# Late batches' normalised transposes and V projections moved into the two lead-in steps of the attention pipeline

A Trainium2 kernel in raw Bass, reviewed for correctness before it was run.

## The reference

~~~python
import numpy as np
import jax
import jax.numpy as jnp
def _softmax(x, axis=-1):
    return jax.nn.softmax(x, axis=axis)
def _gelu(x):
    return jax.nn.gelu(x, approximate=True)
def _silu(x):
    return jax.nn.silu(x)
def _sigmoid(x):
    return jax.nn.sigmoid(x)
def _layernorm(x, axis=-1, eps=1e-05):
    m = jnp.mean(x, axis=axis, keepdims=True)
    v = jnp.var(x, axis=axis, keepdims=True)
    return (x - m) / jnp.sqrt(v + eps)
def _scatter_add(tgt, idx, src, axis=0):
    return tgt.at[idx].add(src)
def _segment_sum(src, seg, n):
    return jax.ops.segment_sum(src, seg, n)
kernel_name = 'mk_sandwich_d1_jaxref_r8_e9c993'
def setup_inputs(seed: int=0):
    np.random.seed(seed)
    _w = jnp.asarray
    def _L0_attn_setup():
        import jax, jax.numpy as jnp
        import numpy as np
        B, T, C = (2, 256, 128)
        LAT = 32
        N_HEAD = 16
        HEAD_DIM = C // N_HEAD
        SCALE = 1.0 / np.sqrt(HEAD_DIM).astype(np.float32)
        key = jax.random.key(seed)
        ks = jax.random.split(key, 9)
        s_in = 0.02
        return {'x': jax.random.normal(ks[0], (B, T, C), dtype=jnp.float32), 'wq_lat': jax.random.normal(ks[1], (C, LAT), dtype=jnp.float32) * s_in, 'wk_lat': jax.random.normal(ks[2], (C, LAT), dtype=jnp.float32) * s_in, 'wv_lat': jax.random.normal(ks[3], (C, LAT), dtype=jnp.float32) * s_in, 'wq_heads': jax.random.normal(ks[4], (LAT, C), dtype=jnp.float32) * s_in, 'wk_heads': jax.random.normal(ks[5], (LAT, C), dtype=jnp.float32) * s_in, 'wv_heads': jax.random.normal(ks[6], (LAT, C), dtype=jnp.float32) * s_in, 'w_proj': jax.random.normal(ks[7], (C, C), dtype=jnp.float32) * s_in, 'b_proj': jnp.zeros((C,), dtype=jnp.float32)}
    _L0_attn_in = _L0_attn_setup()
    def _L0_ffn_setup():
        import jax, jax.numpy as jnp
        import numpy as np
        D = 128
        E = 12
        HS = 2 * D
        HR = 3 * D
        TAU = 1.5
        def _geglu(h):
            a, g = jnp.split(h, 2, axis=-1)
            return a * jax.nn.gelu(g, approximate=False)
        key = jax.random.key(seed)
        ks = jax.random.split(key, 12)
        def xavier(k, shape):
            fan_in, fan_out = (shape[-2], shape[-1])
            lim = jnp.sqrt(6.0 / (fan_in + fan_out))
            return jax.random.uniform(k, shape, jnp.float32, -lim, lim)
        x = jax.random.normal(ks[0], (2, 128, D), jnp.float32)
        Ws1 = xavier(ks[1], (D, 2 * HS))
        bs1 = jnp.zeros((2 * HS,), jnp.float32)
        Ws2 = xavier(ks[2], (HS, D))
        bs2 = jnp.zeros((D,), jnp.float32)
        We1 = xavier(ks[3], (E, D, 2 * HR))
        be1 = jnp.zeros((E, 2 * HR), jnp.float32)
        We2 = xavier(ks[4], (E, HR, D))
        be2 = jnp.zeros((E, D), jnp.float32)
        Wr = xavier(ks[5], (D, E))
        br = jnp.zeros((E,), jnp.float32)
        return {'x': x, 'Ws1': Ws1, 'bs1': bs1, 'Ws2': Ws2, 'bs2': bs2, 'We1': We1, 'be1': be1, 'We2': We2, 'be2': be2, 'Wr': Wr, 'br': br}
    _L0_ffn_in = _L0_ffn_setup()
    _d = {'L0_attn_x': _L0_attn_in['x'], 'L0_attn_wq_lat': _L0_attn_in['wq_lat'], 'L0_attn_wk_lat': _L0_attn_in['wk_lat'], 'L0_attn_wv_lat': _L0_attn_in['wv_lat'], 'L0_attn_wq_heads': _L0_attn_in['wq_heads'], 'L0_attn_wk_heads': _L0_attn_in['wk_heads'], 'L0_attn_wv_heads': _L0_attn_in['wv_heads'], 'L0_attn_w_proj': _L0_attn_in['w_proj'], 'L0_attn_b_proj': _L0_attn_in['b_proj'], 'L0_ffn_Ws1': _L0_ffn_in['Ws1'], 'L0_ffn_bs1': _L0_ffn_in['bs1'], 'L0_ffn_Ws2': _L0_ffn_in['Ws2'], 'L0_ffn_bs2': _L0_ffn_in['bs2'], 'L0_ffn_We1': _L0_ffn_in['We1'], 'L0_ffn_be1': _L0_ffn_in['be1'], 'L0_ffn_We2': _L0_ffn_in['We2'], 'L0_ffn_be2': _L0_ffn_in['be2'], 'L0_ffn_Wr': _L0_ffn_in['Wr'], 'L0_ffn_br': _L0_ffn_in['br']}
    _x0 = _d['L0_attn_x']
    _d['L0_attn_x'] = jax.random.normal(jax.random.fold_in(jax.random.key(seed), 1), (16, 512, 128), dtype=_x0.dtype)
    del _x0
    return _d
def reference(L0_attn_x, L0_attn_wq_lat, L0_attn_wk_lat, L0_attn_wv_lat, L0_attn_wq_heads, L0_attn_wk_heads, L0_attn_wv_heads, L0_attn_w_proj, L0_attn_b_proj, L0_ffn_Ws1, L0_ffn_bs1, L0_ffn_Ws2, L0_ffn_bs2, L0_ffn_We1, L0_ffn_be1, L0_ffn_We2, L0_ffn_be2, L0_ffn_Wr, L0_ffn_br):
    def _L0_attn_ref(x, wq_lat, wk_lat, wv_lat, wq_heads, wk_heads, wv_heads, w_proj, b_proj):
        import jax, jax.numpy as jnp
        import numpy as np
        B, T, C = (2, 256, 128)
        LAT = 32
        N_HEAD = 16
        HEAD_DIM = C // N_HEAD
        SCALE = 1.0 / np.sqrt(HEAD_DIM).astype(np.float32)
        Bx, Tx, Cx = x.shape
        q = x @ wq_lat @ wq_heads
        k = x @ wk_lat @ wk_heads
        v = x @ wv_lat @ wv_heads
        q = q.reshape(Bx, Tx, N_HEAD, HEAD_DIM).transpose(0, 2, 1, 3)
        k = k.reshape(Bx, Tx, N_HEAD, HEAD_DIM).transpose(0, 2, 1, 3)
        v = v.reshape(Bx, Tx, N_HEAD, HEAD_DIM).transpose(0, 2, 1, 3)
        att = jnp.einsum('bhqd,bhkd->bhqk', q, k) * SCALE
        causal = jnp.tril(jnp.ones((Tx, Tx), dtype=bool))
        att = jnp.where(causal[None, None], att, -jnp.inf)
        att = jax.nn.softmax(att, axis=-1)
        y = jnp.einsum('bhqk,bhkd->bhqd', att, v)
        y = y.transpose(0, 2, 1, 3).reshape(Bx, Tx, Cx)
        return y @ w_proj + b_proj
    def _L0_ffn_ref(x, Ws1, bs1, Ws2, bs2, We1, be1, We2, be2, Wr, br):
        import jax, jax.numpy as jnp
        import numpy as np
        D = 128
        E = 12
        HS = 2 * D
        HR = 3 * D
        TAU = 1.5
        def _geglu(h):
            a, g = jnp.split(h, 2, axis=-1)
            return a * jax.nn.gelu(g, approximate=False)
        B, T, Dm = x.shape
        xf = x.reshape(-1, Dm)
        ys = _geglu(xf @ Ws1 + bs1) @ Ws2 + bs2
        logits = (xf @ Wr + br) / TAU
        top_val, top_idx = jax.lax.top_k(logits, 2)
        top_w = jax.nn.softmax(top_val, axis=-1)
        onehot = jax.nn.one_hot(top_idx, E, dtype=x.dtype)
        w = jnp.einsum('nke,nk->ne', onehot, top_w)
        h = jnp.einsum('nd,edh->enh', xf, We1) + be1[:, None, :]
        act = _geglu(h)
        yE = jnp.einsum('enh,ehd->end', act, We2) + be2[:, None, :]
        yr = jnp.einsum('end,ne->nd', yE, w)
        return (ys + yr).reshape(B, T, Dm)
    x = L0_attn_x
    x = x + _layernorm(_L0_attn_ref(_layernorm(x, axis=-1), L0_attn_wq_lat, L0_attn_wk_lat, L0_attn_wv_lat, L0_attn_wq_heads, L0_attn_wk_heads, L0_attn_wv_heads, L0_attn_w_proj, L0_attn_b_proj), axis=-1)
    x = x + _layernorm(_L0_ffn_ref(_layernorm(x, axis=-1), L0_ffn_Ws1, L0_ffn_bs1, L0_ffn_Ws2, L0_ffn_bs2, L0_ffn_We1, L0_ffn_be1, L0_ffn_We2, L0_ffn_be2, L0_ffn_Wr, L0_ffn_br), axis=-1)
    return x
_drawn_inputs = setup_inputs
def setup_inputs(seed=0):
    import zlib
    import numpy as np
    out = dict(_drawn_inputs(seed))
    spreads = {'L0_attn_b_proj': (0.0, 0.1),
     'L0_ffn_bs1': (0.0, 0.1),
     'L0_ffn_bs2': (0.0, 0.1),
     'L0_ffn_be1': (0.0, 0.1),
     'L0_ffn_be2': (0.0, 0.1),
     'L0_ffn_br': (0.0, 0.1)}
    factors = {'L0_attn_wq_lat': 8.0,
     'L0_attn_wk_lat': 8.0,
     'L0_attn_wv_lat': 4.041,
     'L0_attn_wq_heads': 8.0,
     'L0_attn_wk_heads': 8.0,
     'L0_attn_wv_heads': 3.88,
     'L0_attn_w_proj': 3.796}
    for name, (base, spread) in spreads.items():
        noise = np.random.default_rng([zlib.crc32(name.encode()), seed]).standard_normal(out[name].shape)
        drawn = base * np.exp(spread * noise) if base else spread * noise
        out[name] = jnp.asarray(drawn.astype(out[name].dtype))
    for name, factor in factors.items():
        out[name] = (out[name] * factor).astype(out[name].dtype)
    return out
~~~

## The kernel before

This version passed the check below.

Parts that the change does not touch are left out, as marked.

~~~python
from contextlib import ExitStack
import concourse.bass as bass
from concourse import mybir
ALU = mybir.AluOpType
ACT = mybir.ActivationFunctionType
AX = mybir.AxisListType.X
F32 = mybir.dt.float32
BF16 = mybir.dt.bfloat16
I32 = mybir.dt.int32
P = 128
B, T, C = 16, 512, 128
NT = T // P
TILES = B * NT
LAT, HEADS, HD = 32, 16, 8
QUADS = B * HEADS // 4
E, HS, HR = 12, 256, 384
TAU = 1.5
EPS = 1e-5
MASKED = -1e30
RT = 2 * P
ROUTED = -(-(2 * B * T // RT + E - 1) // 4) * 4
FAR = 16.0
HUGE = 3e38
ROW = C + 2
VALUES, PLACE, WEIGHT = slice(0, C), slice(C, C + 1), slice(C + 1, C + 2)
Q_SLOTS = (0, 0, 0, 1, 1, 2)
K_SLOTS = (2, 0, 1, 0, 1, 0)
SLOTS = len(Q_SLOTS)
QK_ROWS = HD * SLOTS
PARTS = tuple(16 * (Q_SLOTS.count(n) + K_SLOTS.count(n)) for n in range(3))
ROWS = P // 2
M_ROWS = slice(ROWS - 3, ROWS)
ROOM = B * T + RT
EXTRA = ROUTED - 2 * B * T // RT
BLANKS = (EXTRA + E) * RT // P
CHUNKS = HR // P
H_BANKS = 4
XS_BANKS = (4, 5)
YT_BANK, Y_BANK = 6, 7
PICK_STEPS, BOTH_STEP, PLACE_STEPS = 13, 12, 9
ROUTE_STEPS = PICK_STEPS + PLACE_STEPS
TABLE_STEPS = 14
# ... lines 43 to 48 left out
FIRST, LAST = -2, QUADS + 1
UNITS = 5
RING = 3
ITEMS = (("max", 0), ("exp", 0), ("max", 1), ("exp", 1), ("turn_back", 0), ("max_rows", 0),
         ("max", 2), ("exp", 2), ("max", 3), ("exp", 3), ("max", 4), ("exp", 4))
AHEAD = {"max": 2, "exp": 0, "max_rows": 1, "turn_back": -2}
EXTRA_ITEMS = {0: (("project", 0),), 1: (("project", 1),), 2: (("gap", 0),)}
DIAGONALS = (0, 2, 1, 3)
PV_BANKS = (6, 7)
PRODUCTS = {("exp", 0): (2, 3), ("exp", 2): (1, 0), ("exp", 3): (1, 1), ("exp", 4): (1, 2)}
LAST_READ = (0, 3, 0, 3, 2)
EARLY = 2
def items(gs):
    return ITEMS + EXTRA_ITEMS.get(gs % 4, ())
def projects(gs):
    return 0 <= gs and gs // 4 + EARLY < B
def present(kind, gs):
    if kind == "gap":
        return False
    if kind == "project":
        return projects(gs)
    return 0 <= gs + AHEAD[kind] < QUADS
def pair_at(gs, kind, n):
    return 2 * ((sum(len(items(k)) for k in range(FIRST, gs)) + items(gs).index((kind, n))) % RING)
ROOT_STEPS = 13
NEWTON = 3
ROOT_OPS = 3 + 3 * NEWTON
ROOT1_OPS = ROOT_OPS + 1
NEWTON_OPS = 4 * NEWTON
SEED_OPS = 4
def seed(dve, sem, done, y, v, half, var):
    dve.wait_ge(sem, done)
    dve.tensor_scalar(v, var, EPS, None, ALU.add).then_inc(sem, 1)
    dve.wait_ge(sem, done + 1)
    dve.tensor_scalar(half.bitcast(I32), v.bitcast(I32), 1, None, ALU.arith_shift_right).then_inc(sem, 1)
    dve.wait_ge(sem, done + 2)
    dve.tensor_scalar(y.bitcast(I32), half.bitcast(I32), -1.0, float(0x5F3759DF), ALU.mult, ALU.add).then_inc(sem, 1)
def newton(pool, passed, sem, done, y, v, t):
    for _ in range(NEWTON):
# ... lines 88 to 98 left out
def build(nc, a, out):
    with ExitStack() as ctx:
        def sb(name, shape, dt=F32):
            return ctx.enter_context(nc.sbuf_tensor(name, shape, dt))
        def sem(name):
            return ctx.enter_context(nc.semaphore(name))
# ... lines 105 to 145 left out
        R = 2 * NT
# ... lines 147 to 226 left out
        ps = ctx.enter_context(nc.psum_tensor("ps", [P, 8, 512], F32))
        qk_dram = nc.dram_tensor("qk_dram", [2, B * HEADS, QK_ROWS, T], BF16).ap()
        beT_dram = nc.dram_tensor("beT_dram", [E, P, 7], F32).ap()
        b2_dram = nc.dram_tensor("b2_dram", [3, 2, C], BF16).ap()
        xn2_dram = nc.dram_tensor("xn2_dram", [B * T, C], F32).ap()
        xs_dram = nc.dram_tensor("xs_dram", [E * ROOM + BLANKS * P, ROW], F32).ap()
        ys_dram = nc.dram_tensor("ys_dram", [(2 * TILES + BLANKS) * P, C], F32).ap()
        X_LOADS = ((0, 2), (2, 4), (4, 8), (8, 16))
# ... lines 235 to 272 left out
        STEPS = B + 8
        TABLE_AT = B + 5
# ... lines 275 to 300 left out
        PAIRS = B // 2
        def summed(n, t):
            return ps[:, 2 * (n % 4) + t // NT, t % NT * C:(t % NT + 1) * C]
        def pair_of(t, n):
            return t[:, R * n:R * n + R]
        def tiles4(t, b):
            return t[:, 4 * b:4 * b + 4, :] if isinstance(b, int) else t[:, bass.ds(4 * b, 4), :]
        GROUPS = tuple(last for _, last in X_LOADS)
        def rows_of_batch_ready(engine, b):
            engine.wait_ge(s_root1, ROOT1_OPS * (1 + sum(b >= last for last in GROUPS)))
            if b >= 2:
                engine.wait_ge(s_xT, b - 1)
        y_flat = y_sb[:].rearrange("p t c -> p (t c)")
        def load_x(engine, n):
            first, last = X_LOADS[n]
            engine.dma_start(x_sb[:, NT * first:NT * last, :],
                             a["L0_attn_x"][first:last].rearrange("b (t p) c -> p (b t) c", p=P)).then_inc(s_x[n], 16)
        def pad(engine, experts):
            engine.wait_ge(s_table, TABLE_STEPS)
            engine.wait_ge(s_zero, 16)
            for e in experts:
                row = engine.value_load(pad_row[0:1, e:e + 1], min_val=0, max_val=E * ROOM - RT)
                at = E * ROOM + (EXTRA + e) * RT
# ... lines 324 to 326 left out
        def _(sp):
# ... lines 328 to 341 left out
            for to, what in small_loads:
                sp.dma_start(to, what, allow_slow_non_contiguous=True).then_inc(s_w2, 16)
            def store_part(par, b, s, n, done):
                for j, copy in enumerate((Q_SLOTS, K_SLOTS)[s]):
# ... lines 346 to 348 left out
            def load_quad(slot, h):
                for rg in range(2):
                    for side in range(2):
                        sp.dma_start(qk[ROWS * rg:ROWS * rg + QK_ROWS, slot, side],
                                     qk_dram[side, bass.ds(4 * h + 2 * rg, 2)].rearrange("r k t -> k r t")).then_inc(s_qk[slot], 16)
            def store_late(heads_at, s, n):
                for j, copy in enumerate((Q_SLOTS, K_SLOTS)[s]):
# ... lines 356 to 363 left out
            store_first(0)
            sp.wait_ge(s_qkset, 1)
            sp.wait_ge(s_first_st[0], sum(PARTS))
            for h in range(3):
                load_quad(h, h)
# ... lines 369 to 372 left out
            for n in range(2):
                sp.dma_start(b2_dram[:, n].rearrange("n (p x) -> p n x", p=P), be_part[:, :, n:n + 1],
                             allow_slow_non_contiguous=True).then_inc(s_bew, 16)
            def step(gs, g):
                if gs == 1:
                    sp.wait_ge(s_bew, 32)
                    sp.dma_start(bias_rows[:], b2_dram).then_inc(s_w2, 16)
                if 0 <= gs and gs + 3 < QUADS:
                    if gs > 0:
                        wait_apart(sp, s_st, UNITS * g, s_passed)
                    if gs == 1:
                        sp.wait_ge(s_first_st[1], sum(PARTS))
                    elif gs % 4 == 1:
                        for n in range(3):
# ... lines 387 to 478 left out
        def _(pool):
# ... lines 480 to 502 left out
            pool.memset(v_cur[:, :, :, :, HD:HD + 1], 1.0)
            pool.wait_ge(s_ident, 1)
            chain(pool.affine_select(out=before[:], in_=before[:], compare_op=ALU.is_gt, fill=0.0, base=0,
                                     pattern=[[1, P]], channel_multiplier=-1))
            pool.tensor_copy(iota_f[:], iota_i[:])
            pool.affine_select(out=mask_q[:], in_=mask_q[:], compare_op=ALU.is_ge, fill=MASKED, base=0,
                               pattern=[[-1, P]], channel_multiplier=1)
            pool.tensor_copy(before_bf[:], before[:])
            pool.tensor_copy(ident_bf[:], ident[:]).then_inc(s_const, 1)
            chain(pool.memset(blank, 0.0))
            pool.tensor_copy(blank[:, :, PLACE], tag_i[:, 0:BLANKS].rearrange("p (r o) -> p r o", o=1)).then_inc(s_zset, 1)
            def mask(blocks, count):
                return pool.affine_select(out=blocks, in_=blocks, compare_op=ALU.is_ge, fill=0.0, base=0,
                                          pattern=[[0, count], [1, P]], channel_multiplier=-1)
            def split_maxima(gs, g):
                buf, done = gs % 2, 4 * (g + 2)
                part_at = [m_part[:, buf, :, k, :] for k in range(3)]
                neg, left = (t[:, buf].rearrange("p (r x) -> p r x", r=2) for t in (m_neg, m_rest))
                ge(pool, s_tm, g + 1)
# ... lines 522 to 529 left out
            def split_rows(gs, g, k):
# ... lines 531 to 542 left out
                elif what == 1:
                    if gs < 4:
                        pool.wait_ge(s_first_st[0], sum(PARTS))
                    else:
                        wait_apart(pool, s_parts[1], PARTS[1] // 4 * first, s_passed)
# ... lines 548 to 555 left out
            def step(gs, g):
                for n in range(UNITS):
                    if n == UNITS - 1 and present("max", gs):
                        split_maxima(gs, g)
                    if 0 <= gs < QUADS:
                        wait_apart(pool, s_exp, UNITS * g + n + 1, s_passed)
                        unit = pT[:, gs % 2, n]
                        if n in (0, 2):
                            masked = mask(unit.rearrange("p (k t) -> p k t", k=2)[:, :, 0:P], 2)
                        elif n in (1, 3):
                            mask(unit.rearrange("p (k t) -> p k t", k=2)[:, :, 0:P], 2)
                            masked = mask(unit.rearrange("p (k t) -> p k t", k=2)[:, :, 3 * P:], 2)
                        else:
                            masked = mask(unit.rearrange("p (i t) -> p i t", i=4)[:, :, 0:P], 4)
                        masked.then_inc(s_masked, 1)
                    if n in (1, 2) and projects(gs):
                        split_rows(gs, g, n - 1)
                if not 0 <= gs + 1 < QUADS:
                    return
                ge(pool, s_pv, NT * (g - 2))
                q = (gs + 1) % 4
                if isinstance(g, int):
                    first = 4 * ((g + 1) // 4)
                    src = v_all[:, first:first + 4, 32 * q:32 * q + 32]
                else:
                    src = v_all[:, bass.ds(g + 1 - q, 4), 32 * q:32 * q + 32]
                pool.tensor_copy(v_cur[:, q, :, :, 0:HD], src.rearrange("p t (h d) -> p t h d", d=HD)).then_inc(s_vcur, 1)
            pool.wait_ge(s_vsb, B)
            quad_steps(pool, step)
            def scatter(ns, n):
                if 0 <= ns - 7 < B:
                    par, b = (ns - 7) % 2, n - 7
                    pool.wait_ge(s_rowl[par], 16 * (b - par) + 32)
                    pool.wait_ge(s_tagged, n - 6)
                    wait_apart(pool, s_idx, n - 6, s_passed)
                    for t in range(NT):
                        for k in range(2):
                            at = bass.IndirectOffsetOnAxis(ap=idx_cur[:, par, k, t:t + 1], axis=0)
                            pool.indirect_dma_start(xs_dram, at, rows_cur[k][:, par, t, :], None).then_inc(s_scat[par], 16)
            skewed(pool, scatter)
            def expert_tile(ns, n):
                if ns < ROUTED:
                    pool.wait_ge(s_xs[ns % 4], 32 * (n // 4 + 1) if isinstance(n, int) else 8 * (n - ns % 4) + 32)
                    if ns >= 4:
                        wait_apart(pool, s_yst[ns % 2], 16 * (n - ns % 2) - 32, s_passed)
                    pool.tensor_copy(place_cur[:, ns % 4], xs[:, ns % 4, :, C]).then_inc(s_tag, 1)
                    pool.tensor_copy(weight_cur[:, ns % 4], xs[:, ns % 4, :, C + 1]).then_inc(s_tag, 1)
                if 0 <= ns - 2:
                    pool.wait_ge(s_tag, 2 * n - 2)
                    wait_apart(pool, s_yesb, n - 1, s_passed)
                    for h in range(2):
                        at = bass.IndirectOffsetOnAxis(ap=place_cur[:, (ns - 2) % 4, h:h + 1], axis=0)
                        pool.indirect_dma_start(ys_dram, at, ys[:, ns % 2, h, :], None).then_inc(s_yst[ns % 2], 16)
            expert_steps(pool, expert_tile)
            for n in range(PAIRS):
# ... lines 611 to 614 left out
        def _(act):
            for n in (0, 1):
                load_x(act, n)
            act.wait_ge(s_latT, 1)
            act.activation(latT[:], ps[0:LAT, 0, 0:3 * P].rearrange("p (n c) -> p n c", n=3), ACT.Copy).then_inc(s_latT_sb, 1)
            act.wait_ge(s_wmul, 1)
            act.activation(w_qkv[:, 0, :], ps[:, 1, 0:C], ACT.Copy, scale=float(HD) ** -0.5)
            act.activation(w_qkv[:, 1:3, :], ps[:, 1, C:3 * C].rearrange("p (n c) -> p n c", n=2), ACT.Copy).then_inc(s_wsb, 1)
            def keep_xT(b):
                act.wait_ge(s_xT, b + 1)
                act.activation(y_flat[:, T * b:T * b + T], ps[:, b % 2, :], ACT.Copy).then_inc(s_xT_sb, 1)
            def keep_v(b):
                act.wait_ge(s_vp, b + 1)
                act.activation(v_all[:, NT * b:NT * b + NT, :], ps[:, 6 + b % 2, :].rearrange("p (t c) -> p t c", c=C),
                               ACT.Copy).then_inc(s_vsb, 1)
            def first_parts(b):
                for s in range(2):
                    act.wait_ge(s_qkp0, 2 * b + s + 1)
                    act.activation(part[:, b, s, 0, :], ps[:, 2 + 2 * b + s, :], ACT.Copy).then_inc(s_first[b][0], 1)
            def second_parts(b):
                for s in range(2):
                    act.wait_ge(s_r0, 2 * b + s + 1)
                    act.activation(part[:, b, s, 1, :], rest[:, b, s, :], ACT.Copy).then_inc(s_first[b][1], 1)
            def normal_rows(b):
                rows_of_batch_ready(act, b)
                for t in range(NT // 2, NT):
                    at = NT * b + t
                    last = act.activation(xn[:, b % 2, t, :], x_sb[:, at, :], ACT.Identity, scale=rstd1[:, at:at + 1],
                                          bias=shift1[:, at:at + 1])
                last.then_inc(s_xn[1], 1)
            normal_rows(0)
            normal_rows(1)
            keep_xT(0)
            first_parts(0)
            normal_rows(2)
            keep_xT(1)
            second_parts(0)
            keep_v(0)
            first_parts(1)
            normal_rows(3)
            keep_xT(2)
            second_parts(1)
            keep_v(1)
            for b in range(3, B):
                if b + 1 < B:
                    normal_rows(b + 1)
                keep_xT(b)
                keep_v(b - 1)
            keep_v(B - 1)
            def copy_rows(gs, g, s):
                first = g - gs % 4
                bank = pair_at(gs, "project", s)
                act.wait_ge(s_qkp, first + 2 * s + 2)
                if gs >= 4:
                    act.wait_ge(s_split, 3 * first - 6 * (1 - s))
                    act.wait_ge(s_parts[0], PARTS[0] // 4 * first)
                else:
                    act.wait_ge(s_first_st[0], sum(PARTS))
                act.activation(rest[:, 0, s, :], ps[:, bank, :], ACT.Copy)
                act.activation(part[:, 0, s, 0, :], ps[:, bank, :], ACT.Copy).then_inc(s_p1, 2)
            def step(gs, g):
                for n in range(UNITS):
                    if 0 <= gs < QUADS:
                        act.wait_ge(s_st, UNITS * g + n + 1)
                        if gs == 0 and n == 0:
                            act.wait_ge(s_zero, 16)
                        if gs >= 2:
                            act.wait_ge(s_pv, NT * (g - 2) + LAST_READ[n] + 1)
                        bank = pair_at(gs, "exp", n)
                        act.activation(pT[:, gs % 2, n, :], ps[:, bank:bank + 2, :].rearrange("p a b -> p (a b)"),
                                       ACT.Exp).then_inc(s_exp, 1)
                    if n == 0 and 0 <= gs - 2 < QUADS:
                        act.wait_ge(s_pv, NT * (g - 1))
                        ge(act, s_tb, g - 3)
                        act.activation(outT[:, gs % 2, :], ps[:, PV_BANKS[gs % 2], :], ACT.Copy).then_inc(s_outT, 1)
                    if n == 1 and present("max_rows", gs):
                        act.wait_ge(s_tm, g + 2)
# ... lines 692 to 694 left out
                        act.activation(mT_sb[:, (gs + 1) % 2, :], ps[0:48, pair_at(gs, "max_rows", 0), 0:64].bitcast(BF16),
                                       ACT.Copy).then_inc(s_mT, 1)
                if gs % 4 < 2 and projects(gs):
                    copy_rows(gs, g, gs % 4)
# ... lines 699 to 703 left out
            def stage_y(ns, n):
                ge(act, s_yT, n - 1)
                act.activation(ycur[:, ns % 2], tiles4(y_sb, n), ACT.Copy).then_inc(s_ycur, 1)
            def shared(ns, n):
                if ns % 2 == 0 and 0 <= ns - 6 < B:
# ... lines 709 to 720 left out
                if 0 <= ns < B:
                    par = ns % 2
                    act.wait_ge(s_yT, n + 1)
                    ge(act, s_proj, n - 1)
                    act.activation(yT[:, par, :], ps[:, 0, :], ACT.Copy).then_inc(s_yTsb, 1)
                if 0 <= ns - 3 < B:
                    par = (ns - 3) % 2
                    act.wait_ge(s_xT2, n - 2)
                    ge(act, s_lg, n - 4)
                    act.activation(xT2[:, par, :], ps[:, 3, :], ACT.Copy)
                    act.activation(tiles4(kept_xT, n - 3), ps[:, 3, :].rearrange("p (t c) -> p t c", c=C), ACT.Copy).then_inc(s_xT2sb, 1)
                if 0 <= ns - 8 < B:
                    act.wait_ge(s_y2, n - 7)
                    act.activation(tiles4(ysum, n - 8), ps[:, 6, :].rearrange("p (t c) -> p t c", c=C), ACT.Copy).then_inc(s_ysum, 1)
                for j in range(2):
                    if j == 1 and ns + 1 < B:
# ... lines 737 to 753 left out
            act.activation(beT[:, :, 0:6], ps[:, 4, 0:6 * E].rearrange("p (e k) -> p e k", e=E), ACT.Copy)
            act.activation(beT[:, :, 6], ps[:, 4, 6 * E:7 * E], ACT.Copy).then_inc(s_beTsb, 1)
            stage_y(0, 0)
            skewed(act, shared)
            pad(act, range(1, E, 2))
            act.wait_ge(s_we, 16 * 2 * E)
            def copy_w1(ns, n):
                e = act.value_load(etile[0:1, bass.ds(n, 1)], min_val=0, max_val=E - 1)
                act.activation(w1_cur[:, ns % 2, :], we1[:, bass.ds(e * (2 * HR), 2 * HR)], ACT.Copy).then_inc(s_w1c, 1)
            def copy_xsT(ns, n):
                act.wait_ge(s_xsT, n + 1)
                act.activation(xsT[:, ns % 2, :], ps[:, XS_BANKS[ns % 2], 0:RT], ACT.Copy).then_inc(s_xsTsb, 1)
            def expert_tile(ns, n):
                if ns < ROUTED:
# ... lines 768 to 793 left out
        def _(pe):
            pe.wait_ge(s_ident, 1)
            pe.wait_ge(s_w, 6 * 16)
            for n in range(3):
                last = pe.transpose(ps[0:LAT, 0, n * P:(n + 1) * P], lat_in[:, n, :], ident[:])
            last.then_inc(s_latT, 1)
            pe.wait_ge(s_latT_sb, 1)
            for n in range(3):
                last = pe.matmul(ps[:, 1, n * C:(n + 1) * C], latT[:, n, :], heads_in[:, n, :], start=True, stop=True)
            last.then_inc(s_wmul, 1)
            pe.wait_ge(s_wsb, 1)
            def turn_xn(b):
                pe.wait_ge(s_xn[0], b + 1)
                pe.wait_ge(s_xn[1], b + 1)
                ge(pe, s_xT_sb, b - 1)
                for t in range(NT):
                    last = pe.transpose(ps[:, b % 2, t * P:(t + 1) * P], xn[:, b % 2, t, :], ident[:])
                last.then_inc(s_xT, 1)
            def first_qk(b):
                pe.wait_ge(s_xT_sb, b + 1)
                for s in range(2):
                    pe.matmul(ps[:, 2 + 2 * b + s, :], w_qkv[:, s, :], y_flat[:, T * b:T * b + T], start=True, stop=True).then_inc(s_qkp0, 1)
            def project_v(b):
                pe.wait_ge(s_xT_sb, b + 1)
                ge(pe, s_vsb, b - 1)
                for t in range(NT):
                    at = T * b + t * P
                    last = pe.matmul(ps[:, 6 + b % 2, t * C:(t + 1) * C], y_flat[:, at:at + P], w_qkv[:, 2, :], start=True, stop=True)
                last.then_inc(s_vp, 1)
            turn_xn(0)
            first_qk(0)
            turn_xn(1)
            project_v(0)
            first_qk(1)
            turn_xn(2)
            project_v(1)
            for b in range(3, B):
                turn_xn(b)
                project_v(b - 1)
            project_v(B - 1)
            pe.wait_ge(s_const, 1)
            pe.wait_ge(s_r0, 2 * EARLY)
            pe.wait_ge(s_vsb, B)
            def rows(i, part_of_q, lo, hi, slot, k):
                base = 64 * (i // 2)
                return qk[base:base + k, slot, part_of_q, i % 2, lo:hi]
            def wait_emptied(gs, g, at):
                back, n = 0, at - RING
                while gs - back >= FIRST:
                    if n < 0:
                        back += 1
                        n += len(items(gs - back))
                    elif not present(items(gs - back)[n][0], gs - back):
                        n -= RING
                    else:
# ... lines 849 to 856 left out
                if kind == "max":
                    pe.wait_ge(s_mxf, UNITS * quad + u + 1)
                elif kind == "exp":
                    pe.wait_ge(s_exp, UNITS * quad + u + 1)
                elif kind == "max_rows":
                    pe.wait_ge(s_mT, quad + 1)
                else:
                    pe.wait_ge(s_yq, quad + 1)
            def project(gs, g, s, bank):
                at = g - gs % 4 + EARLY * NT
                xT = (y_sb[:, at:at + NT] if isinstance(at, int) else y_sb[:, bass.ds(at, NT), :]).rearrange("p t c -> p (t c)")
                pe.matmul(ps[:, bank, :], w_qkv[:, s, :], xT, start=True, stop=True).then_inc(s_qkp, 2)
            def scores_by_query(gs, g, u, bank):
                slot = (gs + 2) % 4
# ... lines 871 to 911 left out
            def products(gs, g, kb):
# ... lines 913 to 917 left out
                if kb < 3:
                    pe.wait_ge(s_masked, UNITS * g + 3 + kb)
                for i in range(4):
                    rg, head = divmod(i, 2)
                    n, at = ((2 * head, 0), (2 * head + 1, 0), (4, 256 * head), (2 * head + 1, 384))[kb]
                    w = T - kb * P
                    last = pe.matmul(ps[32 * i:32 * i + 32, bank, kb * P:T], v_cur[:, slot, kb, i, :],
                                     pT[:, buf, n, 512 * rg + at:512 * rg + at + w], start=(kb == 0), stop=(kb == 3))
                last.then_inc(s_pv, 1)
            def step(gs, g):
                for at, (kind, n) in enumerate(items(gs)):
                    if present(kind, gs):
                        bank = pair_at(gs, kind, n)
                        wait_emptied(gs, g, at)
                        if kind == "max":
                            scores_by_query(gs, g, n, bank)
                        elif kind == "exp":
                            scores_by_key(gs, g, n, bank)
                        elif kind == "max_rows":
                            turn_maxima(gs, g, bank)
                        elif kind == "project":
                            project(gs, g, n, bank)
                        else:
                            turn_back(gs, g, bank)
                    if (kind, n) in PRODUCTS:
                        late, kb = PRODUCTS[kind, n]
                        if 0 <= gs - late < QUADS:
                            products(gs - late, g - late, kb)
            quad_steps(pe, step)
            pe.wait_ge(s_w2, 176)
            pe.wait_ge(s_yq, QUADS)
            pe.wait_ge(s_outT, QUADS)
            pe.transpose(ps[:, 4, 0:7 * E], be_rows[:], ident[0:7 * E, 0:7 * E]).then_inc(s_beT, 1)
            def bias(bank, n):
                row = bias_rows[:, n].rearrange("k (o c) -> k o c", o=1).broadcast_to([3, NT, C])
                pe.matmul(ps[:, bank, :], ones_bf[:], row, start=True, stop=False)
            def shared(ns, n):
# ... lines 955 to 987 left out
                for j in range(2):
                    if 0 <= ns - 7 < B:
                        xT = tiles4(kept_xT, n - 7).rearrange("p t c -> p (t c)")
                        ge(pe, s_gel, 2 * n + j - 14)
                        pe.matmul(ps[:, 4, :], ws1[:, HS + j * P:HS + (j + 1) * P], xT, start=True, stop=True).then_inc(s_hg, 1)
                        ge(pe, s_hid, 2 * n + j - 14)
                        pe.matmul(ps[:, 5, :], ws1[:, j * P:(j + 1) * P], xT, start=True, stop=True).then_inc(s_ha, 1)
                    if j == 0 and 0 <= ns < B:
                        par = ns % 2
# ... lines 997 to 1003 left out
                if ns % 2 == 1 and 0 <= ns - 5 < B:
                    pe.wait_ge(s_lgsb, n - 2 if ns - 3 < B else B)
                    pe.wait_ge(s_rt, ROUTE_STEPS // 2 * (n - 5) + BOTH_STEP)
                    to = ps[:, 7, NT * E:NT * E + R * E]
# ... lines 1008 to 1010 left out
                    earlier = counted.rearrange("p (o e) -> p o e", o=1).broadcast_to([P, R, E])
                    pe.matmul(to, all_bf[:], earlier, start=False, stop=True).then_inc(s_pref, 2)
                if ns == TABLE_AT:
                    tile_table()
            def tile_table():
                pe.wait_ge(s_rt, ROUTE_STEPS * B // 2)
                pe.matmul(ps[0:E, 7, 0:1], counted, all_bf[:, 0:1], start=True, stop=True)
                pe.matmul(ps[:, 7, 16:16 + E], all_bf[:], counted, start=True, stop=True).then_inc(s_tsum, 1)
                pe.wait_ge(s_table, 4)
                pe.matmul(ps[0:E, 3, 0:1], before[0:E, 0:E], small[0:E, 3:4], start=True, stop=False)
                pe.matmul(ps[0:E, 3, 0:1], ident[0:E, 0:E], small[0:E, 3:4], start=False, stop=True).then_inc(s_tsum, 1)
                pe.wait_ge(s_table, 9)
                pe.matmul(ps[0:1, 1, 0:ROUTED], ones[0:E, 0:1], ends[0:E], start=True, stop=True)
                pe.matmul(ps[0:1, 1, ROUTED:2 * ROUTED], small[0:E, 4:5], ends[0:E], start=True, stop=True).then_inc(s_tsum, 1)
            skewed(pe, shared)
            pe.wait_ge(s_ysum, B)
            def turn_rows(ns, j):
                pe.wait_ge(s_xs[ns % 4], 32 * (j // 4 + 1) if isinstance(j, int) else 8 * (j - ns % 4) + 32)
                ge(pe, s_xsTsb, j - 1)
                for h in range(2):
                    last = pe.transpose(ps[:, XS_BANKS[ns % 2], h * P:(h + 1) * P], xs[:, ns % 4, h, VALUES], ident[:])
                last.then_inc(s_xsT, 1)
            def expert_tile(ns, n):
                if ns < ROUTED:
# ... lines 1035 to 1037 left out
                    for k in range(CHUNKS):
# ... lines 1039 to 1041 left out
                        pe.matmul(ps[:, ring, RT:2 * RT], w1_cur[:, par, k * P:(k + 1) * P], xsT[:, par, :],
                                  start=True, stop=True).then_inc(s_he, 1)
                if ns + 1 < ROUTED:
                    turn_rows(ns + 1, n + 1)
# ... lines 1046 to 1062 left out
            for n in range(PAIRS):
                pe.wait_ge(s_pick[n % 3], 32 * (n // 3 + 1))
                ge(pe, s_normal, n - 3)
                for h in range(2):
                    bank = 2 * (n % 4) + h
                    tiles = slice(NT * h, NT * h + NT)
                    for k in range(2):
                        pe.matmul(ps[:, bank, :], ident[:], picked[:, n % 3, tiles, k, :], start=(k == 0), stop=False)
                    shared_y = pair_of(ysum, n)[:, tiles, :]
                    last = pe.matmul(ps[:, bank, :], ident[:], shared_y, start=False, stop=True)
                last.then_inc(s_sum, 1)
        @block.vector
        def _(dve):
            for side in range(2):
                last = dve.memset(qk[:, :, side], float(side))
            last.then_inc(s_qkset, 1)
            roots = 0
            stats = 0
            def statistics(k, first, last_b):
                nonlocal stats
                dve.wait_ge(s_x[k], 16)
                for t in range(NT * first, NT * last_b):
                    last = dve.bn_stats(st[:, t, :], x_sb[:, t, :])
                last.then_inc(s_stats, 1)
                stats += 1
            def moments(k):
# ... lines 1089 to 1109 left out
                then(dve.scalar_tensor_tensor(out=shift1[:, tiles], in0=mv1[:, tiles, 0], scalar=-1.0, in1=y, op0=ALU.mult, op1=ALU.mult))
            def normal_rows(b):
                rows_of_batch_ready(dve, b)
                for t in range(NT // 2):
                    at = NT * b + t
                    last = dve.tensor_scalar(xn[:, b % 2, t, :], x_sb[:, at, :], mv1[:, at, 0:1], rstd1[:, at:at + 1],
                                             ALU.subtract, ALU.mult)
                last.then_inc(s_xn[0], 1)
            def first_rests(b):
                for s in range(2):
# ... lines 1120 to 1131 left out
            first_rests(0)
            normal_rows(2)
            third_parts(0)
            statistics(2, 4, 6)
            first_rests(1)
            normal_rows(3)
            third_parts(1)
            statistics(2, 6, 8)
            moments(2)
            for b in range(4, 8):
                normal_rows(b)
                statistics(3, 2 * b, 2 * b + 2)
            moments(3)
            for b in range(8, B):
                normal_rows(b)
            dve.wait_ge(s_w2, 160)
            dve.tensor_copy(be_part[:, 0, :], be_in[:]).then_inc(s_be, 1)
            dve.wait_ge(s_be, 1)
            dve.tensor_tensor(be_rest[:], be_in[:], be_part[:, 0, :], ALU.subtract).then_inc(s_be, 1)
            dve.wait_ge(s_be, 2)
            dve.tensor_copy(be_part[:, 1, :], be_rest[:]).then_inc(s_be, 1)
            dve.wait_ge(s_be, 3)
            dve.tensor_tensor(be_part[:, 2, :], be_rest[:], be_part[:, 1, :], ALU.subtract).then_inc(s_be, 1)
            def take_maxima(gs, g, u):
                buf, bank = gs % 2, pair_at(gs, "max", u)
                grid = maxima[:, buf]
                to = (grid[:, :, 0, 0:16:5], grid[:, :, 1, 0:16:5], grid[:, :, 0, 11:15], grid[:, :, 1, 11:15], grid[:, :, :, 6:8])[u]
                dve.wait_ge(s_mx, UNITS * (g + 2) + u + 1)
                if u == 0:
                    ge(dve, s_neg, g + 1)
                dve.tensor_reduce(to, ps[:, bank:bank + 2, :].rearrange("p a (j k) -> p a j k", k=P), AX, ALU.max).then_inc(s_mxf, 1)
            def join_maxima(gs, g):
                buf = gs % 2
                ge(dve, s_msplit, 4 * (g + 1))
                dve.wait_ge(s_mxf, UNITS * (g + 3))
                dve.tensor_reduce(m_neg[:, buf].rearrange("p (h a b) -> p h b a", a=2, b=2),
                                  maxima[:, buf].rearrange("p r h (b a s) -> p (r h) b a s", b=2, s=4), AX, ALU.max,
                                  negate=True).then_inc(s_neg, 1)
            def normalise(gs, g):
                o = ps[:, pair_at(gs, "turn_back", 0), :].rearrange("p (t i r) -> p t i r", t=NT, i=4)
                dve.wait_ge(s_tb, g - 1)
                dve.reciprocal(rden[:, gs % 2], o[:, :, :, HD]).then_inc(s_rden, 1)
                dve.wait_ge(s_rden, g - 1)
                q = (gs - 2) % 4
                y4 = (y_sb[:, g - 2 - q:g + 2 - q] if isinstance(g, int) else y_sb[:, bass.ds(g - 2 - q, 4)])
                dve.tensor_tensor(y4[:, :, 32 * q:32 * q + 32].rearrange("p t (i d) -> p t i d", d=HD),
                                  o[:, :, :, 0:HD], rden[:, gs % 2].rearrange("p t (i o) -> p t i o", o=1).broadcast_to([P, NT, 4, HD]),
                                  ALU.mult).then_inc(s_yq, 1)
            def step(gs, g):
                for u in range(UNITS):
                    if u == 2 and present("turn_back", gs):
                        normalise(gs, g)
                    if present("max", gs):
                        take_maxima(gs, g, u)
                if present("max", gs):
                    join_maxima(gs, g)
            quad_steps(dve, step)
            numbers = iota_f[:, ROUTED:].rearrange("p (o e) -> p o e", o=1).broadcast_to([P, R, E])
            def wide(t):
                return t.rearrange("p (t o) -> p t o", o=1).broadcast_to([P, R, E])
            def pick_step(ns, n, i):
                done = ROUTE_STEPS // 2 * (n - 5) + i
# ... lines 1194 to 1402 left out
_OUTS = [((16, 512, 128), "float32")]
def kernel(**inputs):
# ... lines 1405 to 1410 left out
    for name, value in inputs.items():
        v = _np.ascontiguousarray(value)
        arrays[f"in_{name}"] = v
        aps[name] = nc.dram_tensor(f"in_{name}", v.shape, _mybir.dt.from_np(v.dtype), kind="ExternalInput").ap()
    shape, dtype = _OUTS[0]
    out = nc.dram_tensor("out_0_dram", shape, _mybir.dt.from_np(_np.dtype(dtype)), kind="ExternalOutput").ap()
# ... lines 1417 to 1420 left out
~~~

## The change

The change shortens the prologue. Only batches 0 to 7 are normalised and transposed before the attention steps begin; batches 8 to 15 are handled inside steps -2 and -1, one batch per "max" unit, while the exp and product work is still absent. The late batches use PSUM bank 6 for transposes and bank 7 for V, since those product banks are idle until step 1. The one-time fill of `qk` moves from VectorE to GpSimd, and VectorE drops its share of the rows of batches 4 to 7, so that the row statistics finish sooner.

~~~diff
--- before.py
+++ after.py
@@ -57,8 +57,13 @@
 PV_BANKS = (6, 7)
 PRODUCTS = {("exp", 0): (2, 3), ("exp", 2): (1, 0), ("exp", 3): (1, 1), ("exp", 4): (1, 2)}
 LAST_READ = (0, 3, 0, 3, 2)
 EARLY = 2
+LATE = 8
+SHARED_ROWS = tuple(b for b in range(B) if b < 4 or b >= LATE)
+def late_batch(gs, u):
+    b = LATE + UNITS * (gs - FIRST) + u
+    return b if gs < 0 and b < B else None
 def items(gs):
     return ITEMS + EXTRA_ITEMS.get(gs % 4, ())
 def projects(gs):
     return 0 <= gs and gs // 4 + EARLY < B
@@ -310,8 +315,12 @@
             engine.wait_ge(s_root1, ROOT1_OPS * (1 + sum(b >= last for last in GROUPS)))
             if b >= 2:
                 engine.wait_ge(s_xT, b - 1)
         y_flat = y_sb[:].rearrange("p t c -> p (t c)")
+        def xT_bank(b):
+            return b % 2 if b < LATE else 6
+        def v_bank(b):
+            return 6 + b % 2 if b < LATE - 1 else 7
         def load_x(engine, n):
             first, last = X_LOADS[n]
             engine.dma_start(x_sb[:, NT * first:NT * last, :],
                              a["L0_attn_x"][first:last].rearrange("b (t p) c -> p (b t) c", p=P)).then_inc(s_x[n], 16)
@@ -508,8 +517,11 @@
             pool.affine_select(out=mask_q[:], in_=mask_q[:], compare_op=ALU.is_ge, fill=MASKED, base=0,
                                pattern=[[-1, P]], channel_multiplier=1)
             pool.tensor_copy(before_bf[:], before[:])
             pool.tensor_copy(ident_bf[:], ident[:]).then_inc(s_const, 1)
+            for side in range(2):
+                last = pool.memset(qk[:, :, side], float(side))
+            last.then_inc(s_qkset, 1)
             chain(pool.memset(blank, 0.0))
             pool.tensor_copy(blank[:, :, PLACE], tag_i[:, 0:BLANKS].rearrange("p (r o) -> p r o", o=1)).then_inc(s_zset, 1)
             def mask(blocks, count):
                 return pool.affine_select(out=blocks, in_=blocks, compare_op=ALU.is_ge, fill=0.0, base=0,
@@ -571,17 +583,20 @@
                     if n in (1, 2) and projects(gs):
                         split_rows(gs, g, n - 1)
                 if not 0 <= gs + 1 < QUADS:
                     return
+                if gs < 0:
+                    pool.wait_ge(s_vsb, 1)
+                elif gs == NT - 1:
+                    pool.wait_ge(s_vsb, B)
                 ge(pool, s_pv, NT * (g - 2))
                 q = (gs + 1) % 4
                 if isinstance(g, int):
                     first = 4 * ((g + 1) // 4)
                     src = v_all[:, first:first + 4, 32 * q:32 * q + 32]
                 else:
                     src = v_all[:, bass.ds(g + 1 - q, 4), 32 * q:32 * q + 32]
                 pool.tensor_copy(v_cur[:, q, :, :, 0:HD], src.rearrange("p t (h d) -> p t h d", d=HD)).then_inc(s_vcur, 1)
-            pool.wait_ge(s_vsb, B)
             quad_steps(pool, step)
             def scatter(ns, n):
                 if 0 <= ns - 7 < B:
                     par, b = (ns - 7) % 2, n - 7
@@ -621,12 +636,12 @@
             act.activation(w_qkv[:, 0, :], ps[:, 1, 0:C], ACT.Copy, scale=float(HD) ** -0.5)
             act.activation(w_qkv[:, 1:3, :], ps[:, 1, C:3 * C].rearrange("p (n c) -> p n c", n=2), ACT.Copy).then_inc(s_wsb, 1)
             def keep_xT(b):
                 act.wait_ge(s_xT, b + 1)
-                act.activation(y_flat[:, T * b:T * b + T], ps[:, b % 2, :], ACT.Copy).then_inc(s_xT_sb, 1)
+                act.activation(y_flat[:, T * b:T * b + T], ps[:, xT_bank(b), :], ACT.Copy).then_inc(s_xT_sb, 1)
             def keep_v(b):
                 act.wait_ge(s_vp, b + 1)
-                act.activation(v_all[:, NT * b:NT * b + NT, :], ps[:, 6 + b % 2, :].rearrange("p (t c) -> p t c", c=C),
+                act.activation(v_all[:, NT * b:NT * b + NT, :], ps[:, v_bank(b), :].rearrange("p (t c) -> p t c", c=C),
                                ACT.Copy).then_inc(s_vsb, 1)
             def first_parts(b):
                 for s in range(2):
                     act.wait_ge(s_qkp0, 2 * b + s + 1)
@@ -636,9 +651,9 @@
                     act.wait_ge(s_r0, 2 * b + s + 1)
                     act.activation(part[:, b, s, 1, :], rest[:, b, s, :], ACT.Copy).then_inc(s_first[b][1], 1)
             def normal_rows(b):
                 rows_of_batch_ready(act, b)
-                for t in range(NT // 2, NT):
+                for t in range(NT // 2 if b in SHARED_ROWS else 0, NT):
                     at = NT * b + t
                     last = act.activation(xn[:, b % 2, t, :], x_sb[:, at, :], ACT.Identity, scale=rstd1[:, at:at + 1],
                                           bias=shift1[:, at:at + 1])
                 last.then_inc(s_xn[1], 1)
@@ -654,14 +669,12 @@
             normal_rows(3)
             keep_xT(2)
             second_parts(1)
             keep_v(1)
-            for b in range(3, B):
-                if b + 1 < B:
-                    normal_rows(b + 1)
+            for b in range(3, LATE):
+                normal_rows(b + 1)
                 keep_xT(b)
                 keep_v(b - 1)
-            keep_v(B - 1)
             def copy_rows(gs, g, s):
                 first = g - gs % 4
                 bank = pair_at(gs, "project", s)
                 act.wait_ge(s_qkp, first + 2 * s + 2)
@@ -673,8 +686,16 @@
                 act.activation(rest[:, 0, s, :], ps[:, bank, :], ACT.Copy)
                 act.activation(part[:, 0, s, 0, :], ps[:, bank, :], ACT.Copy).then_inc(s_p1, 2)
             def step(gs, g):
                 for n in range(UNITS):
+                    b = late_batch(gs, n)
+                    if b is not None:
+                        if b + 1 < B:
+                            normal_rows(b + 1)
+                        keep_xT(b)
+                        keep_v(b - 1)
+                    if gs == -1 and n == UNITS - 1:
+                        keep_v(B - 1)
                     if 0 <= gs < QUADS:
                         act.wait_ge(s_st, UNITS * g + n + 1)
                         if gs == 0 and n == 0:
                             act.wait_ge(s_zero, 16)
@@ -802,39 +823,38 @@
                 last = pe.matmul(ps[:, 1, n * C:(n + 1) * C], latT[:, n, :], heads_in[:, n, :], start=True, stop=True)
             last.then_inc(s_wmul, 1)
             pe.wait_ge(s_wsb, 1)
             def turn_xn(b):
-                pe.wait_ge(s_xn[0], b + 1)
+                pe.wait_ge(s_xn[0], sum(c <= b for c in SHARED_ROWS))
                 pe.wait_ge(s_xn[1], b + 1)
-                ge(pe, s_xT_sb, b - 1)
+                ge(pe, s_xT_sb, b - 1 if b < LATE else b)
                 for t in range(NT):
-                    last = pe.transpose(ps[:, b % 2, t * P:(t + 1) * P], xn[:, b % 2, t, :], ident[:])
+                    last = pe.transpose(ps[:, xT_bank(b), t * P:(t + 1) * P], xn[:, b % 2, t, :], ident[:])
                 last.then_inc(s_xT, 1)
             def first_qk(b):
                 pe.wait_ge(s_xT_sb, b + 1)
                 for s in range(2):
                     pe.matmul(ps[:, 2 + 2 * b + s, :], w_qkv[:, s, :], y_flat[:, T * b:T * b + T], start=True, stop=True).then_inc(s_qkp0, 1)
             def project_v(b):
                 pe.wait_ge(s_xT_sb, b + 1)
-                ge(pe, s_vsb, b - 1)
+                ge(pe, s_vsb, b - 1 if b < LATE else b)
                 for t in range(NT):
                     at = T * b + t * P
-                    last = pe.matmul(ps[:, 6 + b % 2, t * C:(t + 1) * C], y_flat[:, at:at + P], w_qkv[:, 2, :], start=True, stop=True)
+                    last = pe.matmul(ps[:, v_bank(b), t * C:(t + 1) * C], y_flat[:, at:at + P], w_qkv[:, 2, :], start=True, stop=True)
                 last.then_inc(s_vp, 1)
             turn_xn(0)
             first_qk(0)
             turn_xn(1)
             project_v(0)
             first_qk(1)
             turn_xn(2)
             project_v(1)
-            for b in range(3, B):
+            for b in range(3, LATE):
                 turn_xn(b)
                 project_v(b - 1)
-            project_v(B - 1)
             pe.wait_ge(s_const, 1)
             pe.wait_ge(s_r0, 2 * EARLY)
-            pe.wait_ge(s_vsb, B)
+            pe.wait_ge(s_xT_sb, LATE)
             def rows(i, part_of_q, lo, hi, slot, k):
                 base = 64 * (i // 2)
                 return qk[base:base + k, slot, part_of_q, i % 2, lo:hi]
             def wait_emptied(gs, g, at):
@@ -924,8 +944,12 @@
                     last = pe.matmul(ps[32 * i:32 * i + 32, bank, kb * P:T], v_cur[:, slot, kb, i, :],
                                      pT[:, buf, n, 512 * rg + at:512 * rg + at + w], start=(kb == 0), stop=(kb == 3))
                 last.then_inc(s_pv, 1)
             def step(gs, g):
+                if gs == 0:
+                    pe.wait_ge(s_xT_sb, B)
+                elif gs == 1:
+                    pe.wait_ge(s_vsb, B)
                 for at, (kind, n) in enumerate(items(gs)):
                     if present(kind, gs):
                         bank = pair_at(gs, kind, n)
                         wait_emptied(gs, g, at)
@@ -938,8 +962,13 @@
                         elif kind == "project":
                             project(gs, g, n, bank)
                         else:
                             turn_back(gs, g, bank)
+                    if kind == "max" and late_batch(gs, n) is not None:
+                        turn_xn(late_batch(gs, n))
+                        project_v(late_batch(gs, n) - 1)
+                    if kind == "max" and gs == -1 and n == UNITS - 1:
+                        project_v(B - 1)
                     if (kind, n) in PRODUCTS:
                         late, kb = PRODUCTS[kind, n]
                         if 0 <= gs - late < QUADS:
                             products(gs - late, g - late, kb)
@@ -1072,11 +1101,8 @@
                     last = pe.matmul(ps[:, bank, :], ident[:], shared_y, start=False, stop=True)
                 last.then_inc(s_sum, 1)
         @block.vector
         def _(dve):
-            for side in range(2):
-                last = dve.memset(qk[:, :, side], float(side))
-            last.then_inc(s_qkset, 1)
             roots = 0
             stats = 0
             def statistics(k, first, last_b):
                 nonlocal stats
@@ -1137,14 +1163,10 @@
             normal_rows(3)
             third_parts(1)
             statistics(2, 6, 8)
             moments(2)
-            for b in range(4, 8):
-                normal_rows(b)
-                statistics(3, 2 * b, 2 * b + 2)
+            statistics(3, LATE, B)
             moments(3)
-            for b in range(8, B):
-                normal_rows(b)
             dve.wait_ge(s_w2, 160)
             dve.tensor_copy(be_part[:, 0, :], be_in[:]).then_inc(s_be, 1)
             dve.wait_ge(s_be, 1)
             dve.tensor_tensor(be_rest[:], be_in[:], be_part[:, 0, :], ALU.subtract).then_inc(s_be, 1)
@@ -1178,8 +1200,10 @@
                                   o[:, :, :, 0:HD], rden[:, gs % 2].rearrange("p t (i o) -> p t i o", o=1).broadcast_to([P, NT, 4, HD]),
                                   ALU.mult).then_inc(s_yq, 1)
             def step(gs, g):
                 for u in range(UNITS):
+                    if late_batch(gs, u) is not None:
+                        normal_rows(late_batch(gs, u))
                     if u == 2 and present("turn_back", gs):
                         normalise(gs, g)
                     if present("max", gs):
                         take_maxima(gs, g, u)
~~~

## The check

The check is the build for the chip, then a run in the instruction-level simulator with its race detector on. The run must end, and the outputs must be finite and agree with the reference within bounds. The ways it can end:

A. it passes
B. a data race: two accesses to the same memory (SBUF, PSUM or DRAM) that nothing orders, a PSUM bank conflict among them
C. a semaphore race: a wait that different increments can meet, or an increment or clear that is not ordered with a wait and can change what the wait sees
D. deadlock or hang: instructions wait on each other for ever, whether the build finds the cycle, the simulator stops, or the run times out
E. NaN or inf turns up in an output or on the way
F. wrong values: finite, but they differ from the reference by more than the check allows
G. a read of memory that was never written or still holds another tile's data, or an access out of bounds
H. the build refuses the kernel: no space, an operand or instruction that the hardware rules do not allow, or a check of the builder such as low-precision accumulation
I. the chip stops the program with an error

## The review, before the run

**Batch coverage.** `late_batch` gives 8..12 at gs=-2 and 13, 14, 15 at gs=-1 (units 0 to 2). PE runs `turn_xn` for 0..7 in the prologue and 8..15 late. It runs `project_v` for 0..6 in the prologue, 7..14 late, and 15 at gs=-1, n=4. ACT mirrors this with `keep_xT` and `keep_v`, 16 of each.

**s_xn counts.** VectorE increments `s_xn[0]` for batches 0..3 and 8..15. PE waits for `sum(c <= b for c in SHARED_ROWS)`, which is 4 for b=4..7 and 5 for b=8. ACT increments `s_xn[1]` once per batch; `normal_rows(8)` is its last prologue one, then 9..15 come late. For batches 4..7 ACT writes all four tiles. Safe.

**xn reuse.** Both writers wait for `s_xT >= b - 1`, so the transposes of batch b-2 are done. Safe.

**Deadlock.** At gs=-2:
- `turn_xn(8)` needs VectorE's `normal_rows(8)`, which needs s_xT 7. That is met in the prologue.
- `turn_xn(9)` needs ACT's `normal_rows(9)` and `keep_xT(8)`, which need s_xT 8 and 9.
- VectorE's `normal_rows(10)` needs s_xT 9, and that comes before scores unit 1 on PE.

At gs=-1, ACT's `max_rows` follows its batch 14, as PE's `turn_maxima` follows `turn_xn(14)`. No cycle.

**Banks 0 to 5.** The first ring items have no earlier ring user. `s_r0 >= 4` frees banks 2 to 5, and `s_xT_sb >= 8` frees banks 0 and 1. Safe.

**Bank 7.** V(5), V(7), V(8) and onward use it. `project_v(7)` waits for s_vsb 6, which is `keep_v(5)`. `project_v(8)` waits for 8, which is `keep_v(7)`. The first product in bank 7 is quad 1 at gs=2, after the s_vsb 16 wait at gs=1. Safe.

**Bank 6, among late batches and products.** `turn_xn(9)` waits for s_xT_sb 9, and so on. Quad 0's products start at gs=1, after s_xT_sb 16. Safe.

**Bank 6 at the handover.** `v_bank(6)` is 6, because `6 < LATE - 1`, so the last prologue `project_v(6)` fills bank 6 and ACT's `keep_v(6)` reads it. `xT_bank(8)` is also 6, and `turn_xn(8)` transposes into it.

Among PE's waits before that write are:
- `pe.wait_ge(s_xT_sb, LATE)` and the same value again inside `turn_xn(8)`;
- `s_xn[0] >= 5` and `s_xn[1] >= 9`.

ACT's final prologue trip (b=7) is `normal_rows(8)`, `keep_xT(7)`, `keep_v(6)`. The ninth `s_xn[1]` and the eighth `s_xT_sb` are both raised before `keep_v(6)`. VectorE's `normal_rows(8)` depends on s_root1 and s_xT 7 only.

PE's strongest s_vsb wait so far is 5, from `project_v(6)`; safety needs 7. The removed `pe.wait_ge(s_vsb, B)` used to cover this. The visible inputs of the scores unit in between come from batch 0's parts, whose ACT work ended long before. Its own waits are partly hidden, but its data has no reason to depend on V of batch 6.

So ACT's read of `ps[:, 6, :]` and PE's write of the same bank and partitions are unordered. The Trainium skill's PSUM page says a TensorE write and a ScalarE read in one bank and quadrant must be separated by a semaphore. In likely timing the read finishes first, so values may be right, but no wait establishes it. This place deserves the least trust.

**qk fill on GpSimd.** SP still waits for `s_qkset` before `load_quad`, and PE reads only after those loads. Safe.

**V copies on GpSimd.** Quads 0..3 read batch 0 only, so `s_vsb >= 1` is enough. From gs=3 on, the wait is for 16. Safe provided gs=3 is unrolled, which the `gs < 4` branches indicate.

**Statistics.** One `statistics(3, LATE, B)` replaces four calls. `stats` counts the calls, so `moments(3)` should follow. `s_root1` needs four groups for b >= 8. Safe.

**Numerics and operand shapes.** The arithmetic is the same, except that tiles 0 and 1 of batches 4..7 are now made by ACT with scale and bias instead of by VectorE with subtract and mult; the operand shapes do not change.

Chances: A 13%, B 78%, C 2%, D 3%, E 0.5%, F 1.5%, G 1%, H 0.5%, I 0.5%.

Forecast: B

## The result

The version failed with a data race.

~~~text
PsumBankConflict: PSUM bank conflict (core 0): PE WRITE(ps) and the earlier Activation READ(ps) both use PSUM bank 6, partitions 0-31, and nothing orders them: the earlier instruction is Activation instruction #54 and engine PE is only synchronized with Activation instructions through #53. Two engines may not access one 2048-byte PSUM bank within the same 32-partition quadrant at the same time, reads included and whether or not their bytes overlap (here partitions 0-127 on Activation and 0-127 on PE): the bank is one single-ported RAM per partition and the hardware does not arbitrate. On trn2 the NEFF runs to completion and NRT reports TRAINIUM_NC_ERROR_TYPE_PSUM_COLLISION (NRT_EXEC_COMPLETED_WITH_ERR, code 1004), a colliding read can return corrupted data and a colliding Activation or DVE write is mostly dropped; measured for every pairing of a PE write, an Activation read or write and a DVE read or write in one block, clean across quadrants and across banks. Order the two with a semaphore wait, or put them on different banks. (neuron-cc's scheduler fences such pairs, in a pass concourse does not run; Tile serializes the accesses to each PSUM bank.)
Prior Instruction I-3388 : ACT Activation wait:S[v_projected]>=7 out=[dt.float32@v_all_set+3072:[[8192, 128], [1, 512]]] in=[dt.float32@ps_set+3072:[[4096, 128], [1, 512]], 0, 1, 0] func=ActivationFunctionType.Copy  update:S[v_ready]++1
Current Instruction I-5474 :  PE Matmult wait:S[xnT_ready]>=8 out=[dt.float32@ps_set+3072:[[4096, 128], [1, 128]]] in=[dt.float32@ident_set:[[128, 128], [1, 128]], dt.float32@row_area_set:[[1040, 128], [1, 128]]] start_tensor_calc=True stop_tensor_calc=True is_transpose=True tile_size=(128, 128) tile_position=(0, 0) 
~~~

## The repair

A later version passed the same check. Against the failing version:

~~~diff
--- before.py
+++ after.py
@@ -848,18 +848,19 @@
             first_qk(1)
             turn_xn(2)
             project_v(1)
             for b in range(3, LATE):
                 turn_xn(b)
                 project_v(b - 1)
             pe.wait_ge(s_const, 1)
             pe.wait_ge(s_r0, 2 * EARLY)
             pe.wait_ge(s_xT_sb, LATE)
+            pe.wait_ge(s_vsb, LATE - 1)
             def rows(i, part_of_q, lo, hi, slot, k):
                 base = 64 * (i // 2)
                 return qk[base:base + k, slot, part_of_q, i % 2, lo:hi]
             def wait_emptied(gs, g, at):
                 back, n = 0, at - RING
                 while gs - back >= FIRST:
                     if n < 0:
                         back += 1
                         n += len(items(gs - back))
~~~

## Why

**The two instructions.** The tool's earlier access is an Activation copy with `wait:S[v_projected]>=7`, reading `ps_set+3072` and writing `v_all_set+3072`. The offset 3072 is 6 × 512 elements, so it reads bank 6 and writes batch 6 of `v_all`. In `keep_v(b)` the wait is `act.wait_ge(s_vp, b + 1)`, so 7 means b = 6, and `v_bank(6)` gives 6 because `b < LATE - 1` holds.

The later access is a PE matmul with `is_transpose=True` and `wait:S[xnT_ready]>=8`, writing 128 columns at `ps_set+3072`. `turn_xn(b)` waits for `b - 1 if b < LATE else b`, so 8 fits b = 8. `xT_bank(8)` is also 6, and the start offset is that of t = 0. The message therefore names the first transpose of batch 8 against the evacuation of V of batch 6.

**Why nothing orders them.** On ACT the last prologue trip, b = 7, runs `normal_rows(8)`, then `keep_xT(7)`, then `keep_v(6)`. `keep_xT(7)` raises `s_xT_sb` to 8. `keep_v(6)` is the next instruction and raises `s_vsb` to 7.

On PE the order is `project_v(6)`, then the entry waits ending in `pe.wait_ge(s_xT_sb, LATE)`, then step -2. There, after the first "max" item, comes `turn_xn(8)`. Its waits on `s_xn[1]` and `s_xT_sb` are met by work that precedes `keep_v(6)` on ACT, and `s_xn[0]` is raised by VectorE's `normal_rows(8)`, none of whose waits shown depends on `keep_v(6)`. PE's last wait on `s_vsb` is for 5, inside `project_v(6)`. The next, for 6 in `project_v(7)`, comes after the transposes and would still be one short.

This is what the tool reports. PE is synchronised through Activation #53, and the unordered read is #54, the instruction directly after it.

**How the change opened the gap.** Two edits combine. Late transposes moved from banks 0 and 1 to bank 6. The entry wait `pe.wait_ge(s_vsb, B)` became a wait on `s_xT_sb` alone. The new rule `ge(pe, s_xT_sb, b - 1 if b < LATE else b)` protects bank 6 between one late transpose and the next. For b = 8, however, the previous user of bank 6 was V of batch 6, whose release is counted on `s_vsb`.

**The repair.** It adds one line before the steps: `pe.wait_ge(s_vsb, LATE - 1)`. ACT alone raises `s_vsb`, once per batch and in batch order, so 7 means that the copies of batches 0 to 6 have completed. The increment sits on the copy itself. PE then cannot write bank 6 until that read is done, which cures the race rather than hiding it.

The line adds no cycle. `keep_v(6)` needs `s_vp` 7, which `project_v(6)` has already supplied earlier in PE's order. The repair has no other line, and the version with it passed, so the rest of the change needed no correction for this check.

The wait also holds back the first score unit, which does not use bank 6. The same wait placed only in front of `turn_xn(8)` would be enough for this pair (not run).

**Not settled.** The outcome does not show whether the two accesses would have overlapped in time, or whether the simulated values were already wrong.

## On a chip

It could do harm on a chip if the two accesses overlap: the PSUM page of the Trainium skill says the hardware does not arbitrate a TensorE write against a ScalarE read in one bank and quadrant, that the read mostly returns wrong data, and that the run ends with status 1004. If the copy ran later still, the code shows that the transposes would replace V of batch 6 before it was saved. Nothing shown tells how often real timing would bring the two together.

## The review in hindsight

The review chose the right letter and named the exact pair: `keep_v(6)` reading bank 6 on ACT and `turn_xn(8)` writing it on PE.

The deciding step was to evaluate the new bank functions on both sides of the handover. `v_bank(6)` and `xT_bank(8)` both give 6. The review then compared what PE had waited for with what it needed: "PE's strongest s_vsb wait so far is 5, from `project_v(6)`; safety needs 7." It also saw that the `s_xT_sb` increment from `keep_xT(7)` comes just before `keep_v(6)` on ACT, so that wait stops one instruction short. The tool's #53 and #54 say the same.

One sentence is looser than the rest. The removed `pe.wait_ge(s_vsb, B)` "used to cover this", but the old kernel put the transposes of `xn` in banks 0 and 1, so the hazard needed the new bank. This does not weaken the conclusion.

## What to carry to other kernels

When a change gives a PSUM bank to a new use, find the last user of that bank under the old mapping and check that the new writer's waits cover that user's reader, for instance a wait on the semaphore which that reader raises, for a count that includes its increment. A wait rule written for the steady state, where each use follows one of its own kind, needs a separate check at the first trip after the mapping changes. A semaphore raised by an earlier instruction of an engine proves nothing about the next instruction on that engine, even when the two stand side by side in the code.
